# A change to a kernel

A Trainium2 kernel in raw Bass. Each change is traced through the code before it is run; then its result is given, and at the end why.

## The inputs

From the reference program:

~~~python
kernel_name = 'mk_xattn_seq_d2_seqx_r4_96f1b7'
~~~

The reference program's inputs, by name, type and shape:

~~~text
x: float32 [8, 256, 256]
ctx_1024: float32 [8, 256, 256]
L0_xattn_mmha_wq: float32 [256, 256]
L0_xattn_mmha_wq_b: float32 [256]
L0_xattn_mmha_wk: float32 [256, 256]
L0_xattn_mmha_wk_b: float32 [256]
L0_xattn_mmha_wv: float32 [256, 256]
L0_xattn_mmha_wv_b: float32 [256]
L0_xattn_mmha_wo: float32 [256, 256]
L0_xattn_mmha_wo_b: float32 [256]
L0_xattn_mha_wq: float32 [256, 256]
L0_xattn_mha_wq_b: float32 [256]
L0_xattn_mha_wk: float32 [256, 256]
L0_xattn_mha_wk_b: float32 [256]
L0_xattn_mha_wv: float32 [256, 256]
L0_xattn_mha_wv_b: float32 [256]
L0_xattn_mha_wo: float32 [256, 256]
L0_xattn_mha_wo_b: float32 [256]
L0_xattn_ln1_g: float32 [256]
L0_xattn_ln1_b: float32 [256]
L0_xattn_ln2_g: float32 [256]
L0_xattn_ln2_b: float32 [256]
L0_xattn_ln3_g: float32 [256]
L0_xattn_ln3_b: float32 [256]
L0_xattn_ffn_w1: float32 [256, 1024]
L0_xattn_ffn_b1: float32 [1024]
L0_xattn_ffn_w2: float32 [1024, 256]
L0_xattn_ffn_b2: float32 [256]
L1_xattn_sa_wq: float32 [256, 256]
L1_xattn_sa_bq: float32 [256]
L1_xattn_sa_wk: float32 [256, 256]
L1_xattn_sa_bk: float32 [256]
L1_xattn_sa_wv: float32 [256, 256]
L1_xattn_sa_bv: float32 [256]
L1_xattn_sa_wo: float32 [256, 256]
L1_xattn_sa_bo: float32 [256]
L1_xattn_ca_wq: float32 [256, 256]
L1_xattn_ca_bq: float32 [256]
L1_xattn_ca_wk: float32 [256, 256]
L1_xattn_ca_bk: float32 [256]
L1_xattn_ca_wv: float32 [256, 256]
L1_xattn_ca_bv: float32 [256]
L1_xattn_ca_wo: float32 [256, 256]
L1_xattn_ca_bo: float32 [256]
L1_xattn_ln1_g: float32 [256]
L1_xattn_ln1_b: float32 [256]
L1_xattn_ln2_g: float32 [256]
L1_xattn_ln2_b: float32 [256]
L1_xattn_ln3_g: float32 [256]
L1_xattn_ln3_b: float32 [256]
L1_xattn_router_w: float32 [256, 8]
L1_xattn_router_b: float32 [8]
L1_xattn_e_w1: float32 [8, 256, 1024]
L1_xattn_e_b1: float32 [8, 1024]
L1_xattn_e_w2: float32 [8, 1024, 256]
L1_xattn_e_b2: float32 [8, 256]
~~~

## The kernel

This version passes the check below. Parts that the changes do not touch are left out, as marked.

~~~python
from contextlib import ExitStack
import numpy as np
import concourse.bass as bass
from concourse import mybir
F32 = mybir.dt.float32
F32R = mybir.dt.float32r
BF16 = mybir.dt.bfloat16
U32 = mybir.dt.uint32
I32 = mybir.dt.int32
ALU = mybir.AluOpType
ACT = mybir.ActivationFunctionType
AX_X = mybir.AxisListType.X
P = 128
B, S, D = 8, 256, 256
H, DK = 16, 16
FF, E = 1024, 8
TILES = S // P
# ... lines 18 to 24 stand in the diff
ALL_TILES = B * TILES
EPS = 1e-5
SCALE = DK ** -0.5
MASKED = -1e30
# ... lines 29 to 57 stand in the diff
        for _, kind, lane, arg in steps:
            place[kind, lane, arg] = total.get(kind, 0)
            total[kind] = total.get(kind, 0) + 1
# ... lines 61 to 63 left out
FREE_AT_FIRST = 1
# ... lines 65 to 67 left out
    for steps in SLOTS:
        for _, kind, lane, arg in steps:
# ... lines 70 to 73 left out
WORK, WORK_TOTAL, WORK_PER_BANK = count_work()
def build(nc, t, out):
# ... lines 76 to 92 stand in the diff
            return ctx.enter_context(nc.semaphore(name))
        wq = [sb(f"wq{c}", [P, KC, D]) for c in range(CALLS)]
        wk = [sb(f"wk{c}", [P, KC, D]) for c in range(CALLS)]
        wv = [sb(f"wv{c}", [P, KC, D]) for c in range(CALLS)]
        wo = [sb(f"wo{c}", [P, KC, D]) for c in range(CALLS)]
        w1 = sb("w1", [P, KC, FF])
        w2 = sb("w2", [P, FC, D])
# ... lines 100 to 128 stand in the diff
        hidden = sb("hidden", [P, FC, S])
        stats = sb("stats", [P, TILES, 6])
        mean_var = sb("mean_var", [P, TILES, 2])
        var_eps = sb("var_eps", [P, TILES])
        rstd = sb("rstd", [P, TILES])
        centred = sb("centred", [P, TILES, D])
# ... lines 135 to 138 left out
        s2 = [psum(f"s2_{i}") for i in range(2)]
        pv = [psum(f"pv{i}") for i in range(2)]
        consts = sem("consts")
        loaded = [sem(f"loaded{c}") for c in range(CALLS)]
# ... lines 143 to 150 stand in the diff
        rstd_ready = sem("rstd_ready")
        h_ready = sem("h_ready")
        ctx_T_ready = sem("ctx_T_ready")
        hT_ready = sem("hT_ready")
        q_hi_ready = sem("q_hi_ready")
        k_hi_ready = sem("k_hi_ready")
        q_lo_ready = sem("q_lo_ready")
        k_lo_ready = sem("k_lo_ready")
        v_ready = sem("v_ready")
        stacked = sem("stacked")
        shift_T_ready = sem("shift_T_ready")
        shift_stacked = sem("shift_stacked")
        s1_full = sem("s1_full")
# ... lines 164 to 177 stand in the diff
            return it * WORK_TOTAL + WORK[kind, lane, arg, j][0] + 1
        def bank(kind, lane, arg, j=0):
            return work[WORK[kind, lane, arg, j][1]]
        def freed(kind, lane, arg, j=0):
            return work_free[WORK[kind, lane, arg, j][1]]
        def bank_uses(it, kind, lane, arg, j=0):
            _, b, k = WORK[kind, lane, arg, j]
            return it * WORK_PER_BANK[b] + k + FREE_AT_FIRST
        def call(it, n):
# ... lines 187 to 256 stand in the diff
            pool.memset(minus_half[:], -0.5)
# ... lines 258 to 265 stand in the diff
            pool.affine_select(out=mask_qk[:], in_=mask_qk[:], compare_op=ALU.is_ge, fill=MASKED, base=0, pattern=[[-1, P]], channel_multiplier=1)
            pool.affine_select(out=mask_kq[:], in_=mask_kq[:], compare_op=ALU.is_ge, fill=MASKED, base=0, pattern=[[1, P]], channel_multiplier=-1)
            pool.drain()
            pool.sem_inc(consts, 1)
            for c in range(CALLS):
                for dst, key in ((bq, "q"), (bk, "k")):
                    for half in range(KC):
# ... lines 273 to 284 stand in the diff
            def inverse_root(it, lane, stage):
                pool.wait_ge(var_ready, nth(it, "ln", lane, stage))
                pool.tensor_tensor(rstd[:], var_eps[:], minus_half[:], ALU.pow).then_inc(rstd_ready, 1)
            def add_bias(it, lane, stage):
# ... lines 289 to 303 stand in the diff
                pe.wait_ge(freed(kind, lane, arg, j), bank_uses(it, kind, lane, arg, j))
                return bank(kind, lane, arg, j)
            def transpose_rows(dst, src):
                for k in range(KC):
                    for i in range(TILES):
# ... lines 309 to 323 stand in the diff
                for half in range(KC):
                    for k in range(KC):
                        last = pe.matmul(dst[:, half * S:(half + 1) * S], w[c][:, k, half * P:(half + 1) * P], src[:, k, :], start=(k == 0), stop=(k == KC - 1))
                last.then_inc(work_full, 1)
# ... lines 328 to 338 stand in the diff
                    for k in range(chunks):
# ... lines 340 to 358 stand in the diff
            def shift_T(it, lane, c):
                n = c * LANES + lane
                for i in range(2):
                    pe.wait_ge(s1_free[i], (call(it, n) + 1) * (H // 2) + FREE_AT_FIRST)
                dst = take(it, "shift", lane, c)
                for qt in range(TILES):
                    last = pe.transpose(dst[0:H, qt * P:(qt + 1) * P], neg_max[:, qt, :], ident[:])
                last.then_inc(work_full, 1)
# ... lines 367 to 404 stand in the diff
                    pe.wait_ge(u_ready[i], call(it, n) + 1 + FREE_AT_FIRST)
# ... lines 406 to 412 stand in the diff
                transpose_rows(take(it, "out_T", lane, c), o).then_inc(work_full, 1)
            def out_project(it, lane, c):
                pe.wait_ge(oT_ready, nth(it, "out_T", lane, c))
                project_rows(it, "wo", lane, c, wo[c], oT, KC)
            def up(it, lane, j):
                if j == 0:
                    pe.wait_ge(loaded_ffn, 16 * 2)
                    pe.wait_ge(hT_ready, nth(it, "T", lane, FFN))
                dst = take(it, "up", lane, j)
# ... lines 422 to 428 stand in the diff
                project_rows(it, "down", lane, FFN, w2, hidden, FC)
            with pe.Fori(0, TURNS) as it:
                run(pe, it, {"ctx": ctx_T, "T": rows_T, "q": project_q, "k": project_k, "v": project_v, "max": scores_for_max,
                             "shift": shift_T, "turn": turn, "out_T": out_T, "wo": out_project, "up": up, "down": down}, head)
# ... lines 433 to 442 stand in the diff
                act.drain()
# ... lines 444 to 450 stand in the diff
                def step(it, lane, c):
                    act.wait_ge(work_full, filled(it, kind, lane, c))
                    for half in range(KC):
                        last = act.activation(dst[:, half, :], bank(kind, lane, c)[:, half * S:(half + 1) * S], ACT.Identity, bias=bias[:, c, half:half + 1])
                    last.then_inc(ready, 1)
                return step
            def shift_T(it, lane, c):
                act.wait_ge(work_full, filled(it, "shift", lane, c))
# ... lines 459 to 467 stand in the diff
                act.wait_ge(work_full, filled(it, "up", lane, j))
                for m in range(2):
                    f = 2 * j + m
                    act.activation(hidden[:, f, :], bank("up", lane, j)[:, m * S:(m + 1) * S], ACT.Relu, bias=b1[:, f:f + 1])
                act.drain()
                act.sem_inc(freed("up", lane, j), 1)
                act.sem_inc(hidden_ready, 1)
            def head(it, n, pos):
                if pos == H:
# ... lines 477 to 492 stand in the diff
                for w, raw in ((wq, raw_q), (wk, raw_k)):
                    for k in range(KC):
# ... lines 495 to 498 left out
            dve.drain()
            dve.wait_ge(loaded_rows, 16 * (ROW_LOADS + BIAS_LOADS))
# ... lines 501 to 508 stand in the diff
                for i in range(TILES):
# ... lines 510 to 521 stand in the diff
                def step(it, lane, c):
                    dve.wait_ge(hi_ready, nth(it, kind, lane, c))
                    for half in range(KC):
                        dve.scalar_tensor_tensor(out=dst[:, half, :], in0=bank(kind, lane, c)[:, half * S:(half + 1) * S], scalar=bias[:, c, half:half + 1],
                                                 in1=hi[:, half, :].bitcast(F32), op0=ALU.add, op1=ALU.subtract)
                    dve.drain()
# ... lines 528 to 541 stand in the diff
                dve.wait_ge(s1_full, call(it, n) * H + hd + 1)
                src = s1[hd % 2]
                if CAUSAL[c]:
                    dve.tensor_reduce(neg_max[:, 0, hd:hd + 1], src[:, 0:P], AX_X, ALU.max, negate=True)
                    last = dve.tensor_reduce(neg_max[:, 1, hd:hd + 1], src[:, S:2 * S], AX_X, ALU.max, negate=True)
                else:
# ... lines 548 to 557 stand in the diff
            def normalise(it, lane, c):
                for qt in range(TILES):
                    dve.wait_ge(work_full, filled(it, "turn", lane, c, qt))
                    src = bank("turn", lane, c, qt)[:].rearrange("p (h e) -> p h e", e=2 * DK)
                    dve.reciprocal(inv_sum[:, qt, :], src[:, :, DK])
                    dve.drain()
                    dve.tensor_tensor(o[:, qt, :].rearrange("p (h d) -> p h d", d=DK), src[:, :, 0:DK],
                                      inv_sum[:, qt, :].unsqueeze(2).to_broadcast([P, H, DK]), ALU.mult).then_inc(freed("turn", lane, c, qt), 1)
                dve.drain()
                dve.sem_inc(o_ready, 1)
            def residual(it, kind, lane, arg, stage):
                dve.wait_ge(work_full, filled(it, kind, lane, arg))
                dve.wait_ge(x_biased, nth(it, "T", lane, stage))
                dve.tensor_tensor(x[lane][:], x[lane][:], bank(kind, lane, arg)[:].rearrange("p (t d) -> p t d", t=TILES), ALU.add).then_inc(x_ready, 1)
                dve.drain()
# ... lines 573 to 579 stand in the diff
    place, n = {}, 0
    for steps in SLOTS:
        for _, kind, lane, arg in steps:
# ... lines 583 to 587 left out
GROUP = 256
GT = GROUP // P
TOP = 2
SLOT_TILES = (TOP * B * S + E * (GROUP - 1)) // GROUP
assert SLOT_TILES % 2 == 1
# ... lines 593 to 604 stand in the diff
        b2 = sb("e_b2", [E, D])
        gain = sb("ln3_gain", [P, D])
        shift = sb("ln3_shift", [P, D])
# ... lines 608 to 614 left out
        before = sb("before", [P, P], BF16)
# ... lines 616 to 621 left out
        weighed = [sb(f"weighed{i}", [P, ALL_TILES, E]) for i in range(TOP)]
# ... lines 623 to 636 left out
        def two(name, shape, dt=F32):
            return [sb(f"{name}{i}", shape, dt) for i in range(2)]
        w1 = two("e_w1_", [P, KC, FF])
        w2 = two("e_w2_", [P, FC, D])
        b1_e = two("e_b1_", [P, FC])
        rows = two("rows", [P, GT, D])
        rows_T = two("rows_T", [P, KC, GROUP])
# ... lines 644 to 648 left out
        mean_var = sb("e_mean_var", [P, TILES, 2])
        var_eps = sb("e_var_eps", [P, TILES])
        rstd = sb("e_rstd", [P, TILES])
        centred = sb("centred_e", [P, TILES, D])
        y = two("e_y", [P, TILES, D])
        bank = [ctx.enter_context(nc.psum_tensor(f"moe{i}", [P, 512], F32)) for i in range(8)]
        up_bank, down_bank, turn_bank = bank[0:4], bank[4:6], bank[6:8]
        slots_x = nc.dram_tensor("slots_x", [PLACES * GROUP, D], F32).ap()
# ... lines 657 to 662 stand in the diff
        zeroed = sem("zeroed")
        xT_full, xT_free = sem("xT_full"), sem("xT_free")
# ... lines 665 to 684 left out
        gathered = [sem(f"gathered{b}") for b in range(B)]
# ... lines 686 to 688 left out
        ZERO_LOADS = PLACES * GT // ALL_TILES
        assert ZERO_LOADS * ALL_TILES == PLACES * GT
# ... lines 691 to 696 stand in the diff
            sp.dma_start(gain[:], t["L1_xattn_ln3_g"].partition_broadcast(P)).then_inc(small, 16)
            sp.dma_start(shift[:], t["L1_xattn_ln3_b"].partition_broadcast(P)).then_inc(small, 16)
# ... lines 699 to 708 left out
            def fetch_first(i, e):
                sp.dma_start(w1[i][:], w1_rows[:, bass.ds(e * KC, KC), :]).then_inc(w1_loaded[i], 16)
            def fetch_second(i, e):
                sp.dma_start(w2[i][:], w2_rows[:, bass.ds(e * FC, FC), :]).then_inc(w2_loaded[i], 16)
            def fetch_rows(s, i):
                sp.dma_start(rows[i][:], x_tiles[:, bass.ds(s * GT, GT), :]).then_inc(rows_loaded[i], 16)
            def write(s, i):
                sp.wait_ge(result_ready, s + 1)
                sp.dma_start(y_tiles[:, bass.ds(s * GT, GT), :], result[i][:]).then_inc(written[i], 16)
# ... lines 718 to 725 left out
            with sp.Fori(0, PAIRS) as j:
                for i in range(2):
                    s = j * 2 + i
                    e = expert(s + 2)
                    sp.wait_ge(up_full, (s + 1) * (FC // 2))
# ... lines 731 to 745 left out
            for i in range(2):
                sp.wait_ge(y_out[i], 16 * (B // 2))
        @block.gpsimd
        def _(pool):
# ... lines 750 to 752 left out
            pool.drain()
            pool.affine_select(out=before[:], in_=ones[:], compare_op=ALU.is_gt, fill=0.0, base=0, pattern=[[1, P]], channel_multiplier=-1)
            pool.drain()
            pool.sem_inc(made, 1)
            pool.wait_ge(zeroed, 16 * ZERO_LOADS)
            pool.wait_ge(slots_ready, 1)
            for i in range(ALL_TILES):
                for j in range(TOP):
                    pool.indirect_dma_start(slots_x, bass.IndirectOffsetOnAxis(ap=slot_of[:, j, i:i + 1], axis=0), x_all[:, i, :], None).then_inc(scattered, 16)
            for i in range(2):
                pool.wait_ge(written[i], 16 * (PAIRS + 1 - i) + WRITTEN_AT_FIRST)
            def inverse_root(b):
                pool.wait_ge(var_ready, b + 1)
                pool.tensor_tensor(rstd[:], var_eps[:], minus_half[:], ALU.pow).then_inc(rstd_ready, 1)
            for b in range(B):
                for i in range(b * TILES, (b + 1) * TILES):
                    for j in range(TOP):
                        pool.indirect_dma_start(got[j][:, i, :], None, slots_y, bass.IndirectOffsetOnAxis(ap=slot_of[:, j, i:i + 1], axis=0)).then_inc(gathered[b], 16)
# ... lines 771 to 773 left out
                inverse_root(b)
        @block.tensor
# ... lines 776 to 781 stand in the diff
                    last = pe.transpose(up_bank[g % 4][:, i * P:(i + 1) * P], x_all[:, t0 + i, k * P:(k + 1) * P], ident[:])
                last.then_inc(xT_full, 1)
# ... lines 784 to 806 left out
            def turn(s, i, n):
# ... lines 808 to 812 left out
            def up(s, i, n):
# ... lines 814 to 823 left out
            def down(s, i, n):
# ... lines 825 to 842 left out
        def _(act):
# ... lines 844 to 854 left out
            def turn(s, i):
# ... lines 856 to 872 left out
        def _(dve):
# ... lines 874 to 908 left out
            at = 0
            for step in (1, 2, 4):
                dve.tensor_copy(ends[1 - at][:, 0:step], ends[at][:, 0:step])
                then(dve.tensor_tensor(ends[1 - at][:, step:], ends[at][:, step:], ends[at][:, :-step], ALU.add))
                at = 1 - at
# ... lines 914 to 997 left out
~~~

## The check

Each version is built for the chip and then run in the instruction-level simulator with its race detector on. The run must end, and the outputs must be finite and agree with the reference within bounds. A version can fail by a data race, a semaphore race, a deadlock, NaN or inf, wrong values, a read of memory that it has not written, or a refusal by the build. The simulator fills memory that was never written with NaN and refuses most reads of bytes that still belong to an earlier tile.

## Change 1, to the kernel above

~~~diff
--- before.py
+++ after.py
@@ -18,7 +18,7 @@
 KC = D // P
 FC = FF // P
 HPC = H // KC
-LANES = 2
+LANES = 4
 TURNS = B // LANES
 CALLS = 4
 NCALL = CALLS * LANES
@@ -29,29 +29,29 @@
 FFN, FINAL = "ffn", "final"
 CAUSAL = (True, False, True, False)
 def plan_slot(s):
-    lane, c = s % LANES, s // LANES
     steps = []
-    if c == 0:
-        steps += [(0, "fetch", lane, 0), (0, "ctx", lane, 0), (0, "ln", lane, 0), (1, "T", lane, 0)]
-        first = 3
-    else:
-        steps += [(0, "turn", lane, c - 1), (0, "out_T", lane, c - 1), (1, "wo", lane, c - 1)]
-        if c == 2:
-            steps += [(1, "ln", lane, FFN), (3, "T", lane, FFN)]
-            steps += [(4 + j, "up", lane, j) for j in range(FC // 2)]
-            steps += [(8, "down", lane, FFN), (9, "T", lane, 2)]
-            first = 10
-        elif c == CALLS:
-            steps += [(1, "ln", lane, FINAL), (2, "store", lane, FINAL)]
-        else:
-            steps += [(1, "ln", lane, c), (3, "T", lane, c)]
-            first = 5
-    if c < CALLS:
-        steps += [(first, "q", lane, c), (first, "k", lane, c), (first, "v", lane, c)]
-        steps += [(min(16, first + 3 + h // 2), "max", lane, (c, h)) for h in range(H)]
-        steps += [(16, "shift", lane, c)]
-    return steps
-SLOTS = [plan_slot(s) for s in range(NCALL + LANES)]
+    if 0 <= s - 3 < NCALL:
+        c, lane = divmod(s - 3, LANES)
+        steps += [(0, "turn", lane, c), (2, "out_T", lane, c), (4, "wo", lane, c)]
+        if c == 1:
+            steps += [(5, "ln", lane, FFN), (7, "T", lane, FFN)]
+            steps += [(8 + j, "up", lane, j) for j in range(FC // 2)]
+            steps += [(13, "down", lane, FFN)]
+        elif c == CALLS - 1:
+            steps += [(6, "ln", lane, FINAL), (9, "store", lane, FINAL)]
+    if s < NCALL:
+        c, lane = divmod(s, LANES)
+        if c == 0:
+            steps += [(0, "ctx", lane, 0)]
+        if c != 2:
+            steps += [(0, "ln", lane, c)]
+        steps += [(1, "T", lane, c), (3, "q", lane, c), (4, "k", lane, c), (6, "v", lane, c)]
+    if 0 <= s - 1 < NCALL:
+        c, lane = divmod(s - 1, LANES)
+        steps += [(h, "max", lane, (c, h)) for h in range(H)]
+        steps += [(H, "shift", lane, c)]
+    return sorted(steps, key=lambda step: step[0])
+SLOTS = [plan_slot(s) for s in range(NCALL + 3)]
 def count_steps():
     place, total = {}, {}
     for steps in SLOTS:
@@ -76,17 +76,17 @@
     with ExitStack() as ctx:
         sb = lambda name, shape, dt=F32: ctx.enter_context(nc.sbuf_tensor(name, shape, dt))
         sem = lambda name: ctx.enter_context(nc.semaphore(name))
-        x_all = sb("x_all", [P, ALL_TILES, D])
+        x_rows = nc.dram_tensor("x_rows", [B, S, D], F32).ap()
         ident = sb("ident", [P, P])
         minus_half = sb("minus_half", [P, TILES])
-        attention_part(nc, t, x_all, ident, minus_half)
-        moe_part(nc, t, out, x_all, ident, minus_half)
-def attention_part(nc, t, x_all, ident, minus_half):
+        attention_part(nc, t, x_rows, ident, minus_half)
+        moe_part(nc, t, out, x_rows, ident, minus_half)
+def attention_part(nc, t, x_rows, ident, minus_half):
     with ExitStack() as ctx:
         def sb(name, shape, dt=F32):
             return ctx.enter_context(nc.sbuf_tensor(name, shape, dt))
-        def per_lane(name, shape, dt=F32):
-            return [sb(f"{name}{lane}", shape, dt) for lane in range(LANES)]
+        def ring(n, name, shape, dt=F32):
+            return [sb(f"{name}{i}", shape, dt) for i in range(n)]
         def psum(name):
             return ctx.enter_context(nc.psum_tensor(name, [P, 512], F32))
         def sem(name):
@@ -100,29 +100,32 @@
         bq = sb("bq", [P, CALLS, KC])
         bk = sb("bk", [P, CALLS, KC])
         b1 = sb("b1", [P, FC])
-        bv = sb("bv", [P, CALLS, D])
+        bv = sb("bv", [P, CALLS, KC])
         bo = sb("bo", [P, CALLS, D])
         b2 = sb("b2", [P, D])
-        stages = {0: "L0_xattn_ln1", 1: "L0_xattn_ln2", FFN: "L0_xattn_ln3", 3: "L1_xattn_ln1", FINAL: "L1_xattn_ln2"}
-        gain = {k: sb(f"gain_{k}", [P, D]) for k in stages}
-        shift = {k: sb(f"shift_{k}", [P, D]) for k in stages}
+        pre = {0: "L0_xattn_ln1", 1: "L0_xattn_ln2", FFN: "L0_xattn_ln3"}
+        pre_gain = {k: sb(f"pre_gain_{k}", [P, KC]) for k in pre}
+        pre_shift = {k: sb(f"pre_shift_{k}", [P, KC]) for k in pre}
+        post = {3: "L1_xattn_ln1", FINAL: "L1_xattn_ln2"}
+        gain = {k: sb(f"gain_{k}", [P, D]) for k in post}
+        shift = {k: sb(f"shift_{k}", [P, D]) for k in post}
         ident_b = sb("ident_b", [P, P], BF16)
         mask_qk = sb("mask_qk", [P, P], BF16)
         mask_kq = sb("mask_kq", [P, P], BF16)
-        x_in = per_lane("x_in", [P, TILES, D])
-        ctx_in = per_lane("ctx_in", [P, TILES, D])
-        x = per_lane("x", [P, TILES, D])
-        h = per_lane("h", [P, TILES, D])
-        hT = per_lane("hT", [P, KC, S])
-        cT = per_lane("cT", [P, KC, S])
-        q_stack = per_lane("q_stack", [P, HPC, S], F32R)
-        k_stack = per_lane("k_stack", [P, HPC, S], F32R)
-        v = per_lane("v", [P, TILES, H, 2 * DK])
-        u = per_lane("u", [P, H // 4, S])
+        x = ring(LANES, "x", [P, TILES, D])
+        cT = ring(LANES, "cT", [P, KC, S])
+        q_stack = ring(3, "q_stack", [P, HPC, S], F32R)
+        k_stack = ring(3, "k_stack", [P, HPC, S], F32R)
+        v = ring(3, "v", [P, TILES, H, 2 * DK])
+        ctx_in = ring(2, "ctx_in", [P, TILES, D])
+        h = ring(2, "h", [P, TILES, D])
+        hT = ring(2, "hT", [P, KC, S])
+        u = ring(2, "u", [P, H // 4, S])
         q_hi, q_lo, k_hi, k_lo = (sb(n, [P, KC, S], F32R) for n in ("q_hi", "q_lo", "k_hi", "k_lo"))
+        zeros = sb("zeros", [2, S])
         neg_max = sb("neg_max", [P, TILES, H])
         neg_max_T = sb("neg_max_T", [H, S], F32R)
-        probs = [sb(f"probs{i}", [P, TILES * S]) for i in range(2)]
+        probs = ring(8, "probs", [P, TILES * S])
         inv_sum = sb("inv_sum", [P, TILES, H])
         o = sb("o", [P, TILES, D])
         oT = sb("oT", [P, KC, S])
@@ -143,8 +146,8 @@
         loaded_ffn = sem("loaded_ffn")
         reordered = sem("reordered")
         loaded_rows = sem("loaded_rows")
-        seq_in = [sem(f"seq_in{i}") for i in range(LANES)]
-        x_taken = sem("x_taken")
+        x_in = [sem(f"x_in{i}") for i in range(LANES)]
+        ctx_loaded = [sem(f"ctx_loaded{i}") for i in range(2)]
         work_full = sem("work_full")
         work_free = [sem(f"work_free{i}") for i in range(WORK_BANKS)]
         var_ready = sem("var_ready")
@@ -164,14 +167,14 @@
         s1_free = [sem(f"s1_free{i}") for i in range(2)]
         s2_full = sem("s2_full")
         probs_ready = sem("probs_ready")
-        probs_used = [sem(f"probs_used{i}") for i in range(2)]
+        weighed = [sem(f"weighed{i}") for i in range(2)]
         u_ready = [sem(f"u_ready{i}") for i in range(2)]
         o_ready = sem("o_ready")
         oT_ready = sem("oT_ready")
         x_biased = sem("x_biased")
         x_ready = sem("x_ready")
         hidden_ready = sem("hidden_ready")
-        stored = sem("stored")
+        stored = [sem(f"stored{i}") for i in range(LANES)]
         def nth(it, kind, lane, arg):
             return it * TOTAL[kind] + PLACE[kind, lane, arg] + 1
         def filled(it, kind, lane, arg, j=0):
@@ -187,70 +190,86 @@
             return it * NCALL + n
         def run(engine, it, step, head):
             for s, steps in enumerate(SLOTS):
-                n = s - 1
-                heads = 0 <= n < NCALL
+                n = s - 2
                 for pos in range(H + 1):
+                    if 0 <= n < NCALL and pos == H:
+                        head(it, n, pos)
                     for at, kind, lane, arg in steps:
                         if at == pos and kind in step:
                             step[kind](it, lane, arg)
-                    if heads:
+                    if 0 <= n < NCALL and pos < H:
                         head(it, n, pos)
         layers = ["L0_xattn_mmha_w{}", "L0_xattn_mha_w{}", "L1_xattn_sa_w{}", "L1_xattn_ca_w{}"]
         biases = ["L0_xattn_mmha_w{}_b", "L0_xattn_mha_w{}_b", "L1_xattn_sa_b{}", "L1_xattn_ca_b{}"]
-        ROW_LOADS = 2 * CALLS + 1 + 2 * len(stages)
+        ROW_LOADS = 2 * CALLS + 1 + 2 * len(pre) + 2 * len(post)
         BIAS_LOADS = 2 * CALLS * KC + 1
         block = ctx.enter_context(nc.Block())
         @block.sync
         def _(sp):
-            def load_sequence(it, lane):
-                for src, dst in ((t["x"], x_in[lane]), (t["ctx_1024"], ctx_in[lane])):
-                    rows = src.rearrange("b (t p) d -> p (b t) d", p=P)
-                    sp.dma_start(dst[:], rows[:, bass.ds((it * LANES + lane) * TILES, TILES), :]).then_inc(seq_in[lane], 16)
-            load_sequence(0, 0)
+            def rows_of(src, it, lane):
+                return src.rearrange("b (t p) d -> p (b t) d", p=P)[:, bass.ds((it * LANES + lane) * TILES, TILES), :]
+            def load_x(it, lane):
+                sp.dma_start(x[lane][:], rows_of(t["x"], it, lane)).then_inc(x_in[lane], 16)
+            def load_context(it, lane):
+                sp.dma_start(ctx_in[lane % 2][:], rows_of(t["ctx_1024"], it, lane)).then_inc(ctx_loaded[lane % 2], 16)
+            load_x(0, 0)
+            load_context(0, 0)
             for c in range(CALLS):
                 for w, key in ((raw_q, "q"), (raw_k, "k"), (wv, "v"), (wo, "o")):
                     sp.dma_start(w[c][:], t[layers[c].format(key)].rearrange("(k p) n -> p k n", p=P)).then_inc(loaded[c], 16)
                 if c == 0:
-                    load_sequence(0, 1)
+                    load_x(0, 1)
+                    load_context(0, 1)
+                    for lane in range(2, LANES):
+                        load_x(0, lane)
             for w, name in ((w1, "L0_xattn_ffn_w1"), (w2, "L0_xattn_ffn_w2")):
                 sp.dma_start(w[:], t[name].rearrange("(k p) n -> p k n", p=P)).then_inc(loaded_ffn, 16)
             def stack_q(it, lane, c):
+                buf = call(0, c * LANES + lane) % 3
                 sp.wait_ge(q_hi_ready, nth(it, "q", lane, c))
                 for half in range(KC):
                     for row in (0, 2 * DK):
                         at = half * 64 + row
-                        sp.dma_start(q_stack[lane][at:at + DK].bitcast(F32), q_hi[:, half, :].bitcast(F32)).then_inc(stacked, 16)
+                        sp.dma_start(q_stack[buf][at:at + DK].bitcast(F32), q_hi[:, half, :].bitcast(F32)).then_inc(stacked, 16)
+                rows = q_stack[buf][3 * DK:3 * DK + 65:64].bitcast(F32)
+                sp.dma_start(rows, zeros[:].unsqueeze(1).to_broadcast([2, HPC, S])).then_inc(stacked, 16)
                 sp.wait_ge(q_lo_ready, nth(it, "q", lane, c))
                 for half in range(KC):
                     at = half * 64 + DK
-                    sp.dma_start(q_stack[lane][at:at + DK].bitcast(F32), q_lo[:, half, :].bitcast(F32)).then_inc(stacked, 16)
+                    sp.dma_start(q_stack[buf][at:at + DK].bitcast(F32), q_lo[:, half, :].bitcast(F32)).then_inc(stacked, 16)
             def stack_k(it, lane, c):
+                buf = call(0, c * LANES + lane) % 3
                 sp.wait_ge(k_hi_ready, nth(it, "k", lane, c))
                 for half in range(KC):
                     for row in (0, DK):
                         at = half * 64 + row
-                        sp.dma_start(k_stack[lane][at:at + DK].bitcast(F32), k_hi[:, half, :].bitcast(F32)).then_inc(stacked, 16)
+                        sp.dma_start(k_stack[buf][at:at + DK].bitcast(F32), k_hi[:, half, :].bitcast(F32)).then_inc(stacked, 16)
                 sp.wait_ge(k_lo_ready, nth(it, "k", lane, c))
                 for half in range(KC):
                     at = half * 64 + 2 * DK
-                    sp.dma_start(k_stack[lane][at:at + DK].bitcast(F32), k_lo[:, half, :].bitcast(F32)).then_inc(stacked, 16)
+                    sp.dma_start(k_stack[buf][at:at + DK].bitcast(F32), k_lo[:, half, :].bitcast(F32)).then_inc(stacked, 16)
             def stack_shift(it, lane, c):
                 sp.wait_ge(shift_T_ready, nth(it, "shift", lane, c))
-                for half in range(KC):
-                    at = half * 64 + 3 * DK
-                    sp.dma_start(q_stack[lane][at:at + 1].bitcast(F32), neg_max_T[half * HPC:(half + 1) * HPC, :].bitcast(F32)).then_inc(shift_stacked, 16)
-            def next_sequence(it, lane, c):
-                if c == 0:
-                    sp.wait_ge(x_taken, nth(it, "fetch", lane, 0))
-                    sp.wait_ge(ctx_T_ready, nth(it, "ctx", lane, 0))
-                    load_sequence((it + 1) % TURNS, lane)
-            def shift_and_next(it, lane, c):
-                stack_shift(it, lane, c)
-                next_sequence(it, lane, c)
+                buf = call(0, c * LANES + lane) % 3
+                rows = q_stack[buf][3 * DK:3 * DK + 65:64].bitcast(F32)
+                sp.dma_start(rows, neg_max_T[:].bitcast(F32)).then_inc(shift_stacked, 16)
+            def next_context(it, lane, _):
+                sp.wait_ge(ctx_T_ready, nth(it, "ctx", lane, 0))
+                if lane < 2:
+                    load_context(it, lane + 2)
+                else:
+                    load_context((it + 1) % TURNS, lane - 2)
+            def store(it, lane, _):
+                sp.wait_ge(h_ready, nth(it, "ln", lane, FINAL))
+                sp.dma_start(rows_of(x_rows, it, lane), x[lane][:]).then_inc(stored[lane], 16)
+                sp.wait_ge(stored[lane], 16 * (it + 1))
+                load_x((it + 1) % TURNS, lane)
             with sp.Fori(0, TURNS) as it:
-                run(sp, it, {"q": stack_q, "k": stack_k, "shift": shift_and_next}, lambda it, n, pos: None)
+                run(sp, it, {"ctx": next_context, "q": stack_q, "k": stack_k, "shift": stack_shift, "store": store}, lambda it, n, pos: None)
             for lane in range(LANES):
-                sp.wait_ge(seq_in[lane], 32 * (TURNS + 1))
+                sp.wait_ge(x_in[lane], 16 * (TURNS + 1))
+            for i in range(2):
+                sp.wait_ge(ctx_loaded[i], 16 * (2 * TURNS + 1))
         @block.gpsimd
         def _(pool):
             pool.memset(ident[:], 0.0)
@@ -258,8 +277,9 @@
             pool.memset(mask_qk[:], 0.0)
             pool.memset(mask_kq[:], 0.0)
             pool.memset(ident_b[:], 0.0)
-            for lane in range(LANES):
-                pool.memset(v[lane][:], 1.0)
+            pool.memset(zeros[:], 0.0)
+            for buf in v:
+                pool.memset(buf[:], 1.0)
             pool.drain()
             for m in (ident, ident_b):
                 pool.affine_select(out=m[:], in_=m[:], compare_op=ALU.not_equal, fill=1.0, base=0, pattern=[[-1, P]], channel_multiplier=1)
@@ -273,12 +293,17 @@
                         src = t[biases[c].format(key)].rearrange("(c i d) -> c d i", c=KC, d=DK)[half]
                         with nc.allow_non_contiguous_dma(reason="128 biases"):
                             pool.dma_start(dst[:, c, half:half + 1], src.rearrange("d (i a) -> d i a", a=1)).then_inc(loaded_rows, 16)
-                for dst, key in ((bv, "v"), (bo, "o")):
-                    pool.dma_start(dst[:, c, :], t[biases[c].format(key)].partition_broadcast(P)).then_inc(loaded_rows, 16)
+                with nc.allow_non_contiguous_dma(reason="256 biases"):
+                    pool.dma_start(bv[:, c, :], t[biases[c].format("v")].rearrange("(k p) -> p k", p=P)).then_inc(loaded_rows, 16)
+                pool.dma_start(bo[:, c, :], t[biases[c].format("o")].partition_broadcast(P)).then_inc(loaded_rows, 16)
             with nc.allow_non_contiguous_dma(reason="1024 biases"):
                 pool.dma_start(b1[:], t["L0_xattn_ffn_b1"].rearrange("(f p) -> p f", p=P)).then_inc(loaded_rows, 16)
             pool.dma_start(b2[:], t["L0_xattn_ffn_b2"].partition_broadcast(P)).then_inc(loaded_rows, 16)
-            for k, name in stages.items():
+            for k, name in pre.items():
+                with nc.allow_non_contiguous_dma(reason="256 gains"):
+                    pool.dma_start(pre_gain[k][:], t[name + "_g"].rearrange("(k p) -> p k", p=P)).then_inc(loaded_rows, 16)
+                    pool.dma_start(pre_shift[k][:], t[name + "_b"].rearrange("(k p) -> p k", p=P)).then_inc(loaded_rows, 16)
+            for k, name in post.items():
                 pool.dma_start(gain[k][:], t[name + "_g"].partition_broadcast(P)).then_inc(loaded_rows, 16)
                 pool.dma_start(shift[k][:], t[name + "_b"].partition_broadcast(P)).then_inc(loaded_rows, 16)
             pool.wait_ge(loaded_rows, 16 * (ROW_LOADS + BIAS_LOADS))
@@ -289,15 +314,11 @@
                 pool.wait_ge(work_full, filled(it, "T", lane, stage))
                 row = b2[:] if stage == FFN else bo[:, stage, :]
                 pool.tensor_tensor(x[lane][:], x[lane][:], row.unsqueeze(1).to_broadcast([P, TILES, D]), ALU.add).then_inc(x_biased, 1)
-            def store(it, lane, _):
-                pool.wait_ge(h_ready, nth(it, "ln", lane, FINAL))
-                pool.wait_ge(consts, 1)
-                pool.tensor_copy(x_all[:, bass.ds((it * LANES + lane) * TILES, TILES), :], x[lane][:]).then_inc(stored, 1)
             with pool.Fori(0, TURNS) as it:
-                run(pool, it, {"ln": inverse_root, "T": add_bias, "store": store}, lambda it, n, pos: None)
+                run(pool, it, {"ln": inverse_root, "T": add_bias}, lambda it, n, pos: None)
         @block.tensor
         def _(pe):
-            for free in (*work_free, *s1_free, *u_ready, *probs_used, stored):
+            for free in (*work_free, *s1_free, *u_ready, *weighed):
                 pe.sem_inc(free, FREE_AT_FIRST)
             pe.wait_ge(consts, 1)
             def take(it, kind, lane, arg, j=0):
@@ -309,15 +330,15 @@
                         last = pe.transpose(dst[:, k * S + i * P:k * S + (i + 1) * P], src[:, i, k * P:(k + 1) * P], ident[:])
                 return last
             def ctx_T(it, lane, _):
-                pe.wait_ge(seq_in[lane], 32 * (it + 1))
-                transpose_rows(take(it, "ctx", lane, 0), ctx_in[lane]).then_inc(work_full, 1)
+                pe.wait_ge(ctx_loaded[lane % 2], 16 * (it * 2 + lane // 2 + 1))
+                transpose_rows(take(it, "ctx", lane, 0), ctx_in[lane % 2]).then_inc(work_full, 1)
             def rows_T(it, lane, stage):
                 if stage == 2:
                     pe.wait_ge(x_ready, it * (TOTAL["wo"] + TOTAL["down"]) + X_PLACE["down", lane, FFN] + 1)
                     src = x[lane]
                 else:
                     pe.wait_ge(h_ready, nth(it, "ln", lane, stage))
-                    src = x[lane] if stage == 3 else h[lane]
+                    src = x[lane] if stage == 3 else h[lane % 2]
                 transpose_rows(take(it, "T", lane, stage), src).then_inc(work_full, 1)
             def project(it, kind, lane, c, w, src):
                 dst = take(it, kind, lane, c)
@@ -328,11 +349,11 @@
             def project_q(it, lane, c):
                 pe.wait_ge(reordered, c + 1)
                 pe.wait_ge(hT_ready, nth(it, "T", lane, c))
-                project(it, "q", lane, c, wq, hT[lane])
+                project(it, "q", lane, c, wq, hT[lane % 2])
             def project_k(it, lane, c):
                 if not CAUSAL[c]:
                     pe.wait_ge(ctx_T_ready, nth(it, "ctx", lane, 0))
-                project(it, "k", lane, c, wk, hT[lane] if CAUSAL[c] else cT[lane])
+                project(it, "k", lane, c, wk, hT[lane % 2] if CAUSAL[c] else cT[lane])
             def project_rows(it, kind, lane, arg, w, src, chunks):
                 dst = take(it, kind, lane, arg)
                 for i in range(TILES):
@@ -340,19 +361,19 @@
                         last = pe.matmul(dst[:, i * D:(i + 1) * D], src[:, k, i * P:(i + 1) * P], w[:, k, :], start=(k == 0), stop=(k == chunks - 1))
                 last.then_inc(work_full, 1)
             def project_v(it, lane, c):
-                project_rows(it, "v", lane, c, wv[c], hT[lane] if CAUSAL[c] else cT[lane], KC)
+                project_rows(it, "v", lane, c, wv[c], hT[lane % 2] if CAUSAL[c] else cT[lane], KC)
             def scores_for_max(it, lane, arg):
                 c, hd = arg
                 n = c * LANES + lane
                 if hd == 0:
-                    pe.wait_ge(stacked, 16 * 12 * (call(it, n) + 1))
+                    pe.wait_ge(stacked, 16 * 13 * (call(it, n) + 1))
                 pe.wait_ge(s1_free[hd % 2], call(it, n) * (H // 2) + hd // 2 + FREE_AT_FIRST)
                 i, r = hd % HPC, 64 * (hd // HPC)
                 dst = s1[hd % 2]
                 for qt in range(TILES):
                     keys = (qt + 1) * P if CAUSAL[c] else S
-                    last = pe.matmul(dst[:, qt * S:qt * S + keys], q_stack[lane][r:r + 3 * DK, i, qt * P:(qt + 1) * P],
-                                     k_stack[lane][r:r + 3 * DK, i, 0:keys], start=True, stop=not CAUSAL[c])
+                    last = pe.matmul(dst[:, qt * S:qt * S + keys], q_stack[n % 3][r:r + 4 * DK, i, qt * P:(qt + 1) * P],
+                                     k_stack[n % 3][r:r + 4 * DK, i, 0:keys], start=True, stop=not CAUSAL[c])
                     if CAUSAL[c]:
                         last = pe.matmul(dst[:, qt * S + qt * P:qt * S + keys], ident_b[:], mask_qk[:], start=False, stop=True)
                 last.then_inc(s1_full, 1)
@@ -367,38 +388,40 @@
             def scores(it, n, hd):
                 lane, c = n % LANES, n // LANES
                 if hd == 0:
-                    pe.wait_ge(shift_stacked, 16 * 2 * (call(it, n) + 1))
+                    pe.wait_ge(shift_stacked, 16 * (call(it, n) + 1))
+                if hd >= 2:
+                    pe.wait_ge(probs_ready, call(it, n) * H + hd - 1)
                 i, r = hd % HPC, 64 * (hd // HPC)
                 dst = s2[hd % 2]
                 for kt in range(TILES):
                     q0 = kt * P if CAUSAL[c] else 0
-                    last = pe.matmul(dst[:, kt * S:kt * S + S - q0], k_stack[lane][r:r + 3 * DK + 1, i, kt * P:(kt + 1) * P],
-                                     q_stack[lane][r:r + 3 * DK + 1, i, q0:S], start=True, stop=not CAUSAL[c])
+                    last = pe.matmul(dst[:, kt * S:kt * S + S - q0], k_stack[n % 3][r:r + 4 * DK, i, kt * P:(kt + 1) * P],
+                                     q_stack[n % 3][r:r + 4 * DK, i, q0:S], start=True, stop=not CAUSAL[c])
                     if CAUSAL[c]:
                         last = pe.matmul(dst[:, kt * S:kt * S + P], ident_b[:], mask_kq[:], start=False, stop=True)
                 last.then_inc(s2_full, 1)
-            def weigh_values(it, n, hd):
+            def weigh_values(it, n, g):
                 lane, c = n % LANES, n // LANES
-                half = (hd // 4) % 2
-                dst = pv[hd // 8]
-                if hd == 0:
+                dst, at = pv[g // 2], (g % 2) * S
+                if g == 0:
                     pe.wait_ge(v_ready, nth(it, "v", lane, c))
-                if hd % 8 == 0:
-                    pe.wait_ge(u_ready[hd // 8], call(it, n) + FREE_AT_FIRST)
-                pe.wait_ge(probs_ready, call(it, n) * H + hd + 1)
-                rows = slice(32 * (hd % 4), 32 * (hd % 4) + 32)
+                if g % 2 == 0:
+                    pe.wait_ge(u_ready[g // 2], call(it, n) + FREE_AT_FIRST)
+                pe.wait_ge(probs_ready, call(it, n) * H + 4 * g + 4)
                 for kt in range(TILES):
                     q0 = kt * P if CAUSAL[c] else 0
-                    last = pe.matmul(dst[rows, half * S + q0:(half + 1) * S], v[lane][:, kt, hd, :],
-                                     probs[hd % 2][:, kt * S:kt * S + S - q0], start=(kt == 0), stop=(kt == TILES - 1))
-                last.then_inc(probs_used[hd % 2], 1)
+                    for j in range(4):
+                        hd = 4 * g + j
+                        last = pe.matmul(dst[32 * j:32 * j + 32, at + q0:at + S], v[n % 3][:, kt, hd, :],
+                                         probs[hd % 8][:, kt * S:kt * S + S - q0], start=(kt == 0), stop=(kt == TILES - 1))
+                last.then_inc(weighed[g % 2], 1)
             def head(it, n, pos):
-                if pos == 0:
-                    scores(it, n, 0)
-                if pos + 1 < H:
-                    scores(it, n, pos + 1)
                 if pos < H:
-                    weigh_values(it, n, pos)
+                    scores(it, n, pos)
+                if pos in (5, 9, 13):
+                    weigh_values(it, n, pos // 4 - 1)
+                if pos == H:
+                    weigh_values(it, n, 3)
             def turn(it, lane, c):
                 n = c * LANES + lane
                 for i in range(2):
@@ -406,7 +429,7 @@
                 for qt in range(TILES):
                     dst = take(it, "turn", lane, c, qt)
                     for g in range(H // 4):
-                        last = pe.transpose(dst[:, g * P:(g + 1) * P], u[lane][:, g, qt * P:(qt + 1) * P], ident[:])
+                        last = pe.transpose(dst[:, g * P:(g + 1) * P], u[n % 2][:, g, qt * P:(qt + 1) * P], ident[:])
                     last.then_inc(work_full, 1)
             def out_T(it, lane, c):
                 pe.wait_ge(o_ready, nth(it, "turn", lane, c))
@@ -422,7 +445,7 @@
                 for m in range(2):
                     f = 2 * j + m
                     for k in range(KC):
-                        last = pe.matmul(dst[:, m * S:(m + 1) * S], w1[:, k, f * P:(f + 1) * P], hT[lane][:, k, :], start=(k == 0), stop=(k == KC - 1))
+                        last = pe.matmul(dst[:, m * S:(m + 1) * S], w1[:, k, f * P:(f + 1) * P], hT[lane % 2][:, k, :], start=(k == 0), stop=(k == KC - 1))
                 last.then_inc(work_full, 1)
             def down(it, lane, _):
                 pe.wait_ge(hidden_ready, nth(it, "up", lane, FC // 2 - 1))
@@ -433,10 +456,6 @@
         @block.scalar
         def _(act):
             act.wait_ge(loaded_rows, 16 * (ROW_LOADS + BIAS_LOADS))
-            def fetch(it, lane, _):
-                act.wait_ge(seq_in[lane], 32 * (it + 1))
-                act.wait_ge(stored, it * LANES + FREE_AT_FIRST)
-                act.activation(x[lane][:], x_in[lane][:], ACT.Copy).then_inc(x_taken, 1)
             def ctx_T(it, lane, _):
                 act.wait_ge(work_full, filled(it, "ctx", lane, 0))
                 act.activation(cT[lane][:].rearrange("p k s -> p (k s)"), bank("ctx", lane, 0)[:], ACT.Copy).then_inc(freed("ctx", lane, 0), 1)
@@ -444,7 +463,13 @@
                 act.sem_inc(ctx_T_ready, 1)
             def rows_T(it, lane, stage):
                 act.wait_ge(work_full, filled(it, "T", lane, stage))
-                act.activation(hT[lane][:].rearrange("p k s -> p (k s)"), bank("T", lane, stage)[:], ACT.Copy).then_inc(freed("T", lane, stage), 1)
+                for k in range(KC):
+                    dst, src = hT[lane % 2][:, k, :], bank("T", lane, stage)[:, k * S:(k + 1) * S]
+                    if stage in pre:
+                        last = act.activation(dst, src, ACT.Identity, bias=pre_shift[stage][:, k:k + 1], scale=pre_gain[stage][:, k:k + 1])
+                    else:
+                        last = act.activation(dst, src, ACT.Copy)
+                last.then_inc(freed("T", lane, stage), 1)
                 act.drain()
                 act.sem_inc(hT_ready, 1)
             def hi_part(kind, dst, bias, ready):
@@ -459,9 +484,16 @@
                 act.activation(neg_max_T[:], bank("shift", lane, c)[0:H, 0:S], ACT.Copy).then_inc(shift_T_ready, 1)
                 act.drain()
                 act.sem_inc(freed("shift", lane, c), 1)
+            def values(it, lane, c):
+                act.wait_ge(work_full, filled(it, "v", lane, c))
+                act.activation(v[(c * LANES + lane) % 3][:, :, :, 0:DK], bank("v", lane, c)[:].rearrange("p (t h d) -> p t h d", t=TILES, d=DK), ACT.Copy).then_inc(freed("v", lane, c), 1)
+                act.drain()
+                act.sem_inc(v_ready, 1)
             def out_T(it, lane, c):
                 act.wait_ge(work_full, filled(it, "out_T", lane, c))
-                act.activation(oT[:].rearrange("p k s -> p (k s)"), bank("out_T", lane, c)[:], ACT.Copy).then_inc(oT_ready, 1)
+                for k in range(KC):
+                    last = act.activation(oT[:, k, :], bank("out_T", lane, c)[:, k * S:(k + 1) * S], ACT.Identity, bias=bv[:, c, k:k + 1])
+                last.then_inc(oT_ready, 1)
                 act.drain()
                 act.sem_inc(freed("out_T", lane, c), 1)
             def up(it, lane, j):
@@ -477,16 +509,18 @@
                     return
                 width = S + P if CAUSAL[n // LANES] else TILES * S
                 act.wait_ge(s2_full, call(it, n) * H + pos + 1)
-                act.wait_ge(probs_used[pos % 2], call(it, n) * (H // 2) + pos // 2 + FREE_AT_FIRST)
-                act.activation(probs[pos % 2][:, 0:width], s2[pos % 2][:, 0:width], ACT.Exp, scale=SCALE).then_inc(probs_ready, 1)
+                if pos % 4 == 0:
+                    act.wait_ge(weighed[pos // 4 % 2], call(it, n) * 2 + pos // 8 + FREE_AT_FIRST)
+                act.activation(probs[pos % 8][:, 0:width], s2[pos % 2][:, 0:width], ACT.Exp, scale=SCALE).then_inc(probs_ready, 1)
             with act.Fori(0, TURNS) as it:
-                run(act, it, {"fetch": fetch, "ctx": ctx_T, "T": rows_T, "q": hi_part("q", q_hi, bq, q_hi_ready), "k": hi_part("k", k_hi, bk, k_hi_ready),
+                run(act, it, {"ctx": ctx_T, "v": values, "T": rows_T, "q": hi_part("q", q_hi, bq, q_hi_ready), "k": hi_part("k", k_hi, bk, k_hi_ready),
                               "shift": shift_T, "out_T": out_T, "up": up}, head)
         @block.vector
         def _(dve):
-            for lane in range(LANES):
+            for i in range(3):
                 for r in (32, 96):
-                    dve.memset(k_stack[lane][r:r + 32].bitcast(F32), 1.0)
+                    dve.memset(k_stack[i][r:r + 32].bitcast(F32), 1.0)
+                    dve.memset(q_stack[i][r:r + 32].bitcast(F32), 0.0)
             dve.drain()
             for c in range(CALLS):
                 dve.wait_ge(loaded[c], 16 * 4)
@@ -501,8 +535,8 @@
             dve.wait_ge(consts, 1)
             def norm(it, lane, stage):
                 if stage == 0:
-                    dve.wait_ge(x_taken, nth(it, "fetch", lane, 0))
-                src, dst = x[lane], (x[lane] if stage in (3, FINAL) else h[lane])
+                    dve.wait_ge(x_in[lane], 16 * (it + 1))
+                src = x[lane]
                 for i in range(TILES):
                     dve.bn_stats(stats[:, i, :], src[:, i, :])
                 dve.drain()
@@ -510,12 +544,16 @@
                     dve.bn_aggr(mean_var[:, i, :], stats[:, i, :])
                 dve.drain()
                 dve.tensor_scalar(var_eps[:], mean_var[:, :, 1], EPS, None, ALU.add).then_inc(var_ready, 1)
-                for i in range(TILES):
-                    dve.scalar_tensor_tensor(out=centred[:, i, :], in0=src[:, i, :], scalar=mean_var[:, i, 0:1], in1=gain[stage][:], op0=ALU.subtract, op1=ALU.mult)
-                dve.drain()
+                if stage in post:
+                    for i in range(TILES):
+                        dve.scalar_tensor_tensor(out=centred[:, i, :], in0=src[:, i, :], scalar=mean_var[:, i, 0:1], in1=gain[stage][:], op0=ALU.subtract, op1=ALU.mult)
+                    dve.drain()
                 dve.wait_ge(rstd_ready, nth(it, "ln", lane, stage))
                 for i in range(TILES):
-                    last = dve.scalar_tensor_tensor(out=dst[:, i, :], in0=centred[:, i, :], scalar=rstd[:, i:i + 1], in1=shift[stage][:], op0=ALU.mult, op1=ALU.add)
+                    if stage in post:
+                        last = dve.scalar_tensor_tensor(out=src[:, i, :], in0=centred[:, i, :], scalar=rstd[:, i:i + 1], in1=shift[stage][:], op0=ALU.mult, op1=ALU.add)
+                    else:
+                        last = dve.tensor_scalar(h[lane % 2][:, i, :], src[:, i, :], mean_var[:, i, 0:1], rstd[:, i:i + 1], ALU.subtract, ALU.mult)
                 last.then_inc(h_ready, 1)
                 dve.drain()
             def lo_part(kind, hi, dst, bias, hi_ready, ready):
@@ -528,14 +566,6 @@
                     dve.sem_inc(ready, 1)
                     dve.sem_inc(freed(kind, lane, c), 1)
                 return step
-            def values(it, lane, c):
-                dve.wait_ge(work_full, filled(it, "v", lane, c))
-                for i in range(TILES):
-                    dve.tensor_tensor(v[lane][:, i, :, 0:DK], bank("v", lane, c)[:, i * D:(i + 1) * D].rearrange("p (h d) -> p h d", d=DK),
-                                      bv[:, c, :].rearrange("p (h d) -> p h d", d=DK), ALU.add)
-                dve.drain()
-                dve.sem_inc(v_ready, 1)
-                dve.sem_inc(freed("v", lane, c), 1)
             def row_max(it, lane, arg):
                 c, hd = arg
                 n = c * LANES + lane
@@ -548,10 +578,10 @@
                     last = dve.tensor_reduce(neg_max[:, :, hd], src[:].rearrange("p (t s) -> p t s", t=TILES), AX_X, ALU.max, negate=True)
                 last.then_inc(s1_free[hd % 2], 1)
             def copy_out(it, n, i):
-                dve.wait_ge(probs_used[1], call(it, n) * (H // 2) + 4 * (i + 1) + FREE_AT_FIRST)
-                dve.tensor_copy(u[n % LANES][:, 2 * i:2 * i + 2, :].rearrange("p g s -> p (g s)"), pv[i][:]).then_inc(u_ready[i], 1)
+                dve.wait_ge(weighed[1], call(it, n) * 2 + i + 1 + FREE_AT_FIRST)
+                dve.tensor_copy(u[n % 2][:, 2 * i:2 * i + 2, :].rearrange("p g s -> p (g s)"), pv[i][:]).then_inc(u_ready[i], 1)
             def head(it, n, pos):
-                if pos == 9:
+                if pos == 11:
                     copy_out(it, n, 0)
                 if pos == H:
                     copy_out(it, n, 1)
@@ -573,7 +603,7 @@
                 dve.sem_inc(freed(kind, lane, arg), 1)
             with dve.Fori(0, TURNS) as it:
                 run(dve, it, {"ln": norm, "q": lo_part("q", q_hi, q_lo, bq, q_hi_ready, q_lo_ready), "k": lo_part("k", k_hi, k_lo, bk, k_hi_ready, k_lo_ready),
-                              "v": values, "max": row_max, "turn": normalise,
+                              "max": row_max, "turn": normalise,
                               "wo": lambda it, lane, c: residual(it, "wo", lane, c, c),
                               "down": lambda it, lane, _: residual(it, "down", lane, FFN, FFN)}, head)
 def count_residuals():
@@ -593,12 +623,13 @@
 PAIRS = SLOT_TILES // 2
 PLACES = SLOT_TILES + 1
 WRITTEN_AT_FIRST = 16
-def moe_part(nc, t, out, x_all, ident, minus_half):
+def moe_part(nc, t, out, x_rows, ident, minus_half):
     with ExitStack() as ctx:
         def sb(name, shape, dt=F32):
             return ctx.enter_context(nc.sbuf_tensor(name, shape, dt))
         def sem(name):
             return ctx.enter_context(nc.semaphore(name))
+        x_all = sb("x_all", [P, ALL_TILES, D])
         rw = sb("rw", [P, KC, E])
         rb = sb("rb", [P, E])
         b1 = sb("e_b1", [P, E, FC])
@@ -657,6 +688,7 @@
         slots_y = nc.dram_tensor("slots_y", [SLOT_TILES * GROUP, D], F32).ap()
         x_tiles = slots_x.rearrange("(s g p) d -> p (s g) d", p=P, g=GT)
         y_tiles = slots_y.rearrange("(s g p) d -> p (s g) d", p=P, g=GT)
+        x_loaded = [sem(f"x_loaded{g}") for g in range(ALL_TILES // 4)]
         small = sem("small_loaded")
         made = sem("made")
         zero_made = sem("zero_made")
@@ -691,6 +723,8 @@
         block = ctx.enter_context(nc.Block())
         @block.sync
         def _(sp):
+            for g in range(ALL_TILES // 4):
+                sp.dma_start(x_all[:, 4 * g:4 * g + 4, :], x_rows.rearrange("b (t p) d -> p (b t) d", p=P)[:, 4 * g:4 * g + 4, :]).then_inc(x_loaded[g], 16)
             sp.dma_start(rw[:], t["L1_xattn_router_w"].rearrange("(k p) n -> p k n", p=P)).then_inc(small, 16)
             sp.dma_start(rb[:], t["L1_xattn_router_b"].partition_broadcast(P)).then_inc(small, 16)
             sp.dma_start(b2[:], t["L1_xattn_e_b2"]).then_inc(small, 16)
@@ -776,6 +810,7 @@
         def _(pe):
             for g in range(KC * ALL_TILES // 4):
                 k, t0 = g % KC, 4 * (g // KC)
+                pe.wait_ge(x_loaded[g // KC], 16)
                 if g >= 4:
                     pe.wait_ge(xT_free, g - 3)
                 for i in range(4):
~~~

### Trace

1. Hunks in order.
 - `LANES = 4`: TURNS 2, NCALL 16.
 - `plan_slot` is rewritten: 19 slots, with turn/out_T/wo for call s-3, projections for s, max/shift for s-1, and heads for s-2.
 - `x_all` leaves the attention part, and DRAM `x_rows` appears.
 - Buffers become rings: x and cT 4; q_stack, k_stack and v 3; ctx_in, h, hT and u 2; probs 8. `zeros` is new, and `bv` and `pre_*` become per-partition columns.
 - Semaphores: `x_in`, `ctx_loaded`, `weighed` and `stored[lane]` replace the old ones.
 - SP loads, stacking, shift and store change. Pool drops its store.
 - PE: max and scores contract 64 rows; weigh_values goes by groups of four heads.
 - Act: scaled T copies, `values`, biased out_T. DVE: shorter norm, new memsets, new copy_out waits.
 - MoE: x_all is loaded by DMA under `x_loaded[g]`.

2. Space, bytes per partition. Weights wq..w2 take 49152; biases, gains and masks about 10.2K. x and cT take 16384, q_stack and k_stack 49152, v 12288. ctx_in, h and hT take 12288, u 8192, hi/lo 8192, probs 16384. hidden, o, oT and centred take 14336, and the small ones with ident about 3K. The sum is near 199.6K, against about 208 KiB usable on SBUF (the Trainium skill's figure). `raw_q` and `raw_k` are defined in lines left out; separate buffers would add 16384 and overflow. The printed lines do not show which holds, so this stays a risk.

3. Do dependencies of the plan point backwards?
 - For lane 0, wo of c=0 is slot 3 position 4; ln of c=1 is slot 4 position 0.
 - c=1 has wo in slot 7 position 4, FFN ln at 5, T at 7, up at 8–11, down at 13. T of c=2 is slot 8 position 1 and waits on `X_PLACE["down", ...]`.
 - c=3 ln is slot 12, after wo of c=2 in slot 11. Lane 3 FINAL is slot 18, the last.
 `sorted` is stable, so PLACE counts match execution order. The plan is consistent.

4. Ring of three: is q_stack[n%3] rewritten while still read? Call n is stacked in slot n position 3; call n-3 has its last scores in slot n-1 position 15. SP waits `q_hi_ready`, which follows `work_full` of PE's q projection, issued after those scores. The Trainium skill's tensor engine page has MATMULs complete in program order, so the order holds. At the turn boundary n=15 and next n=0 share buffer 0, but slots 16–18 drain first. v[n%3] closes likewise through `work_full` of v.

5. Rows 48–63 in the 64-row contraction. DVE memsets q_stack 32:64 and 96:128 to 0 and k_stack to 1.0. Rows 32–47 are then overwritten by q_hi and k_lo. Row 48 gets zeros by DMA, and later the shift. Is row 48 of call n-3 still there at max? No: the zero DMA counts in `stacked`, 4+1+2 for q plus 4+2 for k, exactly 13, and PE waits `16 * 13 * (call + 1)`. The next call's stacking needs its q projection at position 3, after that wait, so no foreign increment fills the count. `zeros` is memset before `consts`, which PE waits on before any projection. The memsets precede `reordered`, which project_q waits on.

6. Shift DMA. Rows `[48:113:64]` are partitions 48 and 112, dim 0 stepping partitions, which the DMA page's rule about dim 0 permits. Sizes are 2*8*256 = 16*256, head order half*8+i; the old code also matched [1,8,256] with [8,256]. `shift_stacked` is one DMA per call, waited as `16 * (call + 1)`. Act's next write of `neg_max_T` waits on the next shift's `work_full`, which PE issues after that wait in the same slot. Closed.

7. probs and `weighed`. For call 0, exp 0 waits weighed[0]>=1 and exp 4 weighed[1]>=1, both initial. Exp 8 waits weighed[0]>=2, which group 0 gives at PE position 5; exp 12 waits weighed[1]>=2 from group 1 at position 9. Group g waits for 4g+4 exps. Scores(5) needs 4 exps, scores(9) needs 8, scores(13) needs 12: no cycle. In call 1, exp 0 needs 3, which is both groups of call 0 plus one. s2 is guarded by `probs_ready >= hd - 1`; heads 0 and 1 by group 3's wait for all 16 earlier exps.

8. Four accumulation groups are open at once: kt outside, j inside. Each writes `dst[32*j:32*j+32]`, its own quadrant. The PSUM page says a start clears the bank on the written quadrants only, so j=1 does not clear j=0. An odd g clears bits of finished data only. Causal kt=1 lands on at+128..at+256, already written by kt=0. Values hold.

9. copy_out 0 at position 11 waits weighed[1]>=2*call+2, met by PE position 9; copy_out 1 at H waits 2*call+3, met by group 3, issued before steps at H. The following call's group 0 waits u_ready[0], so pv is not overwritten. u[n%2] is read by turn in slot n+3 and rewritten in slot n+4.

10. h and hT by lane%2. In slot 7, FFN lane 0 uses h[0], while call 7 (lane 3) uses h[1]. Slot 8, lane 0, writes h[0] after DVE has waited for down at slot 7 position 13, past the FFN transposes. FFN ln at position 5 follows wo's `work_full` at 4, past T of the previous slot. Act's hT writes follow `work_full` of T, behind all earlier PE reads.

11. Act's T uses scale and bias [P,1] operands: gain*xhat+shift, transposed. `tensor_scalar` takes two fp32 pointer scalars, legal. bv added after normalising equals bv added to v, and `(k p) -> p k` matches oT. Loads counted: 8+1+6+4+17 = 36, as waited. Act writes v after the `loaded_rows` wait, whose DMAs Pool issues behind the drain of the memsets.

12. Loads. ctx_loaded[0] expects 1, 2, 3, 4 for lanes 0, 2 of two turns, final 5 = 2*TURNS+1. x_in ends at 3 per lane. x is reloaded only after `stored[lane]` has its 16*(it+1). SP blocking there at position 9 holds up the shift at H for a while, but FINAL ln at 6 needs nothing from SP.

13. Work banks: dve frees turn before ctx is needed; act frees T, v and out_T; dve frees q and k after act's `hi_ready`. Every free is served by work PE has already issued. No cycle is found.

14. MoE. PE waits x_loaded[g//KC], indices 0–3, four groups. Pool's scatter reads x_all after `slots_ready`, behind the router that needs all transposes; its exact chain is in lines left out. x_rows was written under `stored`, waited before the block ends.

15. Weighing: no fault is certain on the printed lines. The riskiest new access is the zero row of q_stack against the shift row and the max matmuls, closed by `pe.wait_ge(stacked, 16 * 13 * (call(it, n) + 1))`. The unseen raw buffers (space) and possible name clashes with the unseen MoE tensors remain. The forecast is that the version passes, with a build refusal next in likelihood.

Verdict before the run: it passes the check (chance of passing: 77 in 100).

### Result

The version passed the check.

## Why change 1 passed

A near version deadlocked:

~~~text
DeadlockException: Deadlock detected!
simulate(): machine quiescent with 17 timeline(s) still parked — deadlock:
  Core 0: PE waits for DVE, DVE waits for PE.
  The program has branches, so an instruction said to be still to come may never run.
  Core 0: PE is stuck at I-1300 (Matmult, kernel.py:330): work_free1 (Sem116) is 10 and must be >= 11. DVE I-7724 (EventSemaphore, just before kernel.py:541) adds 1 on each pass of its loop, and DVE is stuck in that loop at I-7991; 85 more instructions would add
~~~

From that version to this one:

~~~diff
--- before.py
+++ after.py
@@ -51,5 +51,5 @@
         steps += [(h, "max", lane, (c, h)) for h in range(H)]
         steps += [(H, "shift", lane, c)]
-    return steps
+    return sorted(steps, key=lambda step: step[0])
 SLOTS = [plan_slot(s) for s in range(NCALL + 3)]
 def count_steps():
~~~

The easiest place to break is the numbering of steps. `run` issues a slot by position (`if at == pos and kind in step`), while the counter loops walk `for steps in SLOTS: for _, kind, lane, arg in steps`, ignoring the position. `bank_uses` and `nth` then use those counts as wait values, so list order must equal issue order. This rule comes from the code; the body of `count_work` is left out. `return sorted(steps, key=lambda step: step[0])` keeps it. The sort is stable, and `run` also takes equal positions in list order, so wo and k, both at position 4, agree.

The near version returned the list unsorted. In slot 3 it lists turn, out_T and wo first, then ctx, ln, T and q. Execution reaches ctx at position 0 and T at position 1, before out_T at 2 and wo at 4. Both are therefore counted as later bank uses than work not yet issued, and PE can park on a free that only PE's own later work can lead to.

The message fits: PE sits at a Matmult with `work_free1` "is 10 and must be >= 11", and DVE, which would add to it, waits for PE. By the diff's numbering line 330 is the `pe.transpose` of `transpose_rows`, so a transposing step is parked; the message does not name which step, nor which unissued use it waits behind. In slots 0 to 2 the bank-using steps are already listed in position order.

On a chip. No chip run of this version is shown, and a pass in the simulator leaves that open.

The trace in hindsight. Step 3 decided it: "`sorted` is stable, so PLACE counts match execution order". It applied this to PLACE; the near run shows the same for the work-bank counts, which step 13 closed without numbering one bank.

Step 10 is false in "Slot 8, lane 0, writes h[0]": call 8 has c = 2, and `if c != 2` omits its ln. The next writer of h[0] is FFN ln of lane 2 in slot 9, behind slot 7's FFN transposes.

Step 2 left the total open because the raw buffers are not printed; the pass settles that it fits, and step 15's name clashes too. Steps 5 and 14 leaned on left-out lines for `reordered` and the router chain, and step 13 on unprinted bank assignments.

To carry over. When a change rewrites a schedule table that one loop issues by position and another counts in list order to make semaphore values, check that both orders agree within each slot, ties included.
